# A change to a kernel

A Trainium2 kernel in raw Bass. Each change is traced through the code before it is run; then its result is given, and at the end why.

## The inputs

The reference program's inputs, by name, type and shape:

~~~text
x: float32 [1, 1024, 128]
cond_1024: float32 [1, 128]
ctx_1024: float32 [1, 6404, 128]
L0_xcond_q_mu: float32 [1, 1, 128]
L0_xcond_q_logsig: float32 [1, 1, 128]
L0_xcond_lnkv_g: float32 [128]
L0_xcond_lnkv_b: float32 [128]
L0_xcond_lnq_g: float32 [128]
L0_xcond_lnq_b: float32 [128]
L0_xcond_lnm_g: float32 [128]
L0_xcond_lnm_b: float32 [128]
L0_xcond_lnp_g: float32 [128]
L0_xcond_lnp_b: float32 [128]
L0_xcond_wk: float32 [128, 128]
L0_xcond_bk: float32 [128]
L0_xcond_wv: float32 [128, 128]
L0_xcond_bv: float32 [128]
L0_xcond_wq: float32 [128, 128]
L0_xcond_bq: float32 [128]
L0_xcond_wu: float32 [128, 128]
L0_xcond_bu: float32 [128]
L0_xcond_w1: float32 [128, 128]
L0_xcond_b1: float32 [128]
L0_xcond_w2: float32 [128, 128]
L0_xcond_b2: float32 [128]
L0_ffn_ln1_w: float32 [128]
L0_ffn_ln1_b: float32 [128]
L0_ffn_q_w: float32 [128, 128]
L0_ffn_q_b: float32 [128]
L0_ffn_k_w: float32 [128, 128]
L0_ffn_k_b: float32 [128]
L0_ffn_v_w: float32 [128, 128]
L0_ffn_v_b: float32 [128]
L0_ffn_o_w: float32 [128, 128]
L0_ffn_o_b: float32 [128]
L0_ffn_ln2_w: float32 [128]
L0_ffn_ln2_b: float32 [128]
L0_ffn_router_w: float32 [128, 16]
L0_ffn_fc1_w: float32 [16, 128, 512]
L0_ffn_fc1_b: float32 [16, 512]
L0_ffn_fc2_w: float32 [16, 512, 128]
L0_ffn_fc2_b: float32 [16, 128]
L1_xcond_ln1_w: float32 [128]
L1_xcond_ln1_b: float32 [128]
L1_xcond_ln2_w: float32 [128]
L1_xcond_ln2_b: float32 [128]
L1_xcond_Wq: float32 [1024, 128]
L1_xcond_Wkv: float32 [2048, 128]
L1_xcond_Wo: float32 [128, 1024]
L1_ffn_rW1: float32 [128, 256]
L1_ffn_rb1: float32 [256]
L1_ffn_rW2: float32 [256, 4]
L1_ffn_rb2: float32 [4]
L1_ffn_We1: float32 [4, 128, 512]
L1_ffn_be1: float32 [4, 512]
L1_ffn_We2: float32 [4, 512, 128]
L1_ffn_be2: float32 [4, 128]
~~~

## The kernel

This version passes the check below. Parts that the changes do not touch are left out, as marked.

~~~python
import concourse.bass as bass
from concourse import mybir
from contextlib import ExitStack
F32 = mybir.dt.float32
F32R = mybir.dt.float32r
BF16 = mybir.dt.bfloat16
U32 = mybir.dt.uint32
ALU = mybir.AluOpType
ACT = mybir.ActivationFunctionType
AX = mybir.AxisListType.X
ds = bass.ds
P = 128
D = 128
TOKENS = 1024
TT = TOKENS // P
# ... lines 16 to 27 left out
NG = H0 // GROUP
# ... lines 29 to 38 left out
assert CAP == P and REST0 % P == 0
# ... lines 40 to 62 left out
class Core:
    def __init__(self, nc, ctx):
        self.nc, self.ctx, self.signals, self.names = nc, ctx, {}, 0
        self.ps = ctx.enter_context(nc.psum_tensor("banks", [P, 8, 512], F32))
# ... lines 67 to 73 left out
    def col(self, name, n=0):
        at = sum(COL_N[:COLS.index(name)]) + n
        return self.cols[:, at:at + 1]
    def row(self, name, parts=P):
# ... lines 78 to 82 left out
def load_constants(k, A, before):
    loaded, made = k.sig("constants_loaded"), k.sig("constants_made")
    with k.nc.Block() as block:
# ... lines 86 to 93 left out
        def _(pool):
# ... lines 95 to 98 left out
            pool.affine_select(out=k.ident[:], in_=k.ident[:], compare_op=ALU.not_equal, fill=1.0, base=0,
# ... lines 100 to 130 left out
def transpose_rows(k, src, dst, gain=None, shift=None):
    turned, kept = k.sig("turned"), k.sig("turned_kept")
    with k.nc.Block() as block:
# ... lines 134 to 146 left out
        def _(act):
# ... lines 148 to 150 left out
            else:
                act.activation(dst[:, 512:1024], k.ps[:, 1, :], ACT.Identity, bias=shift,
                               scale=gain).then_inc(kept.sem, 1)
# ... lines 154 to 184 left out
def split_columns(k, v, bank, bias, scale, whole, high, low):
    keep(k, v, v.tensor_scalar(whole, bank, bias, scale, ALU.add, ALU.mult))
# ... lines 187 to 190 left out
def start_context(k, A, sp, pieces):
    whole = A["ctx_1024"][0, 0:CT * P, :].rearrange("(p t) d -> p t d", t=CT)
    short = A["ctx_1024"][0, CT * P:CTX, :].rearrange("(o p) d -> p o d", o=1)
    for n, (piece, parts, a, tiles) in enumerate(pieces):
        sp.dma_start(piece, whole[:, a:a + tiles, :] if a < CT else short) \
          .then_inc(k.sig(f"context_loaded_{n}").sem, 16)
def normalise_context(k, pieces):
# ... lines 198 to 201 left out
    with k.nc.Block() as block:
# ... lines 203 to 206 left out
        def _(v):
# ... lines 208 to 218 left out
            for n, (piece, parts, a, tiles) in enumerate(pieces):
# ... lines 220 to 232 left out
        def _(pool):
            for n, (piece, parts, a, tiles) in enumerate(pieces):
# ... lines 235 to 238 left out
        def _(act):
            for n, (piece, parts, a, tiles) in enumerate(pieces):
                act.wait_ge(shifted.sem, shifted.at(n + 1))
                for t in range(VECTOR if tiles > VECTOR else 0, tiles):
                    last = act.activation(piece[:, t, :], piece[:, t, :], ACT.Identity,
                                          bias=k.shift[0:parts, a + t:a + t + 1],
                                          scale=k.stat[0:parts, 2, a + t:a + t + 1])
# ... lines 246 to 249 left out
def slot_keys_values(k, rows, rest, k_high, k_low, values):
# ... lines 251 to 256 left out
    with ExitStack() as ctx:
# ... lines 258 to 264 left out
        with nc.Block() as block:
# ... lines 266 to 288 left out
            def turn(pe, i, r, tiles, parts):
# ... lines 290 to 330 left out
            def steps(engine, ahead, behind):
                ahead(engine, 0, 0, PREP, P)
                ahead(engine, 1, 1, PREP, P)
                behind(engine, 0, 0, PREP, P)
                with engine.Fori(1, N // 2) as m:
                    i = m * 2
                    ahead(engine, i, 0, PREP, P)
                    behind(engine, i - 1, 1, PREP, P)
                    ahead(engine, i + 1, 1, PREP, P)
                    behind(engine, i, 0, PREP, P)
                ahead(engine, None, 0, 1, REST)
# ... lines 342 to 347 left out
            def _(pe):
                steps(pe, turn, project)
# ... lines 350 to 372 left out
def slot_scores_and_updates(k, k_high, k_low, values, q_high, q_low, total, meanwhile):
# ... lines 374 to 378 left out
    with ExitStack() as ctx:
# ... lines 380 to 383 left out
        scores = [k.ps[:, bank:bank + 2, :] for bank in (0, 2, 6)]
# ... lines 385 to 397 left out
        with nc.Block() as block:
            @block.gpsimd
            def _(pool):
                def stage(i, r, parts):
                    if not early(i):
                        pool.wait_ge(scores_s.sem, scores_s.at(1 - RING) + i)
                    for n, source in enumerate((k_high, k_low)):
# ... lines 405 to 418 left out
                assert CT // RING * RING + RING > CT
# ... lines 420 to 425 left out
            def _(pe):
                def score(i, r):
# ... lines 428 to 430 left out
                    for c in range(2):
                        cols = slice(c * 512, (c + 1) * 512)
                        pe.matmul(scores[r][:, c, :], key[:, r, 0, :], q_high[:, cols], start=True, stop=False)
                        pe.matmul(scores[r][:, c, :], key[:, r, 1, :], q_high[:, cols], start=False, stop=False)
                        last = pe.matmul(scores[r][:, c, :], key[:, r, 0, :], q_low[:, cols], start=False, stop=True)
# ... lines 436 to 452 left out
            def _(v):
                def bound(i, r, parts):
                    v.wait_ge(scores_s.sem, scores_s.at(1) + i)
                    v.reduce_max(small[0:parts, r, 0:1], scores[r][0:parts].rearrange("p b c -> p (b c)"),
# ... lines 457 to 460 left out
                def invert(i, r, parts):
# ... lines 462 to 470 left out
                def step(i, r, parts):
# ... lines 472 to 475 left out
                    invert(*before, P)
# ... lines 477 to 481 left out
                invert(CT, CT % RING, REST)
                count(CT, CT % RING, REST)
            @block.scalar
            def _(act):
                def step(i, r, parts):
# ... lines 487 to 490 left out
                    act.activation(probs[0:parts, r, :], scores[r][0:parts].rearrange("p b c -> p (b c)"), ACT.Exp,
                                   bias=small[0:parts, r, 1:2], scale=SLOT_SCALE,
# ... lines 493 to 609 left out
def causal_parts(k, xaT, spare, context, queries_by_row, keys_by_row, values, zeros, mask, peaks, sent):
    nc = k.nc
    S = {name: k.sig("parts_" + name) for name in ("cleared", "laid", "projected", "whole", "high", "low", "zeroed")}
    scale = 0
    with nc.Block() as block:
        @block.gpsimd
        def _(pool):
# ... lines 617 to 625 left out
            pool.affine_select(out=mask[:], in_=mask[:], compare_op=ALU.is_ge, fill=NEG, base=0, pattern=[[-1, P]],
# ... lines 627 to 635 left out
        assert SQUARE[first:first + 3] == ["L0_ffn_q_w", "L0_ffn_k_w", "L0_ffn_v_w"]
# ... lines 637 to 646 left out
        def _(v):
            v.wait_ge(S["laid"].sem, S["laid"].at(3))
            for n, half in enumerate(halves):
                v.wait_ge(S["projected"].sem, S["projected"].at(4 * n + 4))
                for m, (whole, name) in enumerate(((context, "L0_ffn_q_b"), (spare, "L0_ffn_k_b"))):
# ... lines 652 to 657 left out
                for m, (whole, rows, high, low) in enumerate(((context, queries_by_row, HIGH, MIXED),
# ... lines 659 to 665 left out
        def _(act):
            act.wait_ge(S["laid"].sem, S["laid"].at(3))
            for n, half in enumerate(halves):
                for m, (whole, rows, other) in enumerate(((context, queries_by_row, OTHER),
# ... lines 670 to 678 left out
def causal_order():
    pieces = lambda a, b: [(x, min(b, (x // 512 + 1) * 512)) for x in [a] + [c for c in (512,) if a < c < b]]
    fills = [(t, a, b, pair) for t in range(TT) for a, b in pieces(0, (t + 1) * P) for pair in range(2)]
    scores = [[(j, a, b, pair) for a, b in pieces(0, TOKENS - j * P) for pair in range(2)] for j in range(TT)]
    order = [("queries", 0), ("keys", 0)] + [("fill", 0) + f for f in fills] + [("shift", 0)]
    for g in range(NG):
        ahead = [("queries", g + 1), ("keys", g + 1)] + [("fill", g + 1) + f for f in fills] if g + 1 < NG else []
        behind = []
        for j in range(TT):
            behind += [("score", g) + s for s in scores[j]]
            if j:
                behind.append(("add", g, j - 1))
        if g:
            ahead.insert(min(4, len(ahead)), ("back", g - 1))
        order += ahead[:2]
        ahead = ahead[2:]
        for entry in behind:
            order.append(entry)
            if entry[0] == "score" and ahead:
                order.append(ahead.pop(0))
        order += ahead
        if g + 1 < NG:
            order.append(("shift", g + 1))
        order += [("add", g, TT - 1), ("keep", g)]
    order.append(("back", NG - 1))
    return order
def causal_attention(k, xaT, spare, context, sent):
    nc = k.nc
    with ExitStack() as ctx:
# ... lines 708 to 726 left out
        order = causal_order()
        units = [unit for unit in order if unit[0] not in ("add", "keep")]
        place = {unit: n for n, unit in enumerate(units)}
        by_vector = [unit for unit in units if unit[0] in ("fill", "back")]
        by_scalar = [unit for unit in units if unit[0] not in ("fill", "back")]
        taken = {unit: ("taken_vector", n + 1) for n, unit in enumerate(by_vector)}
        taken.update({unit: ("taken_scalar", n + 1) for n, unit in enumerate(by_scalar)})
# ... lines 734 to 737 left out
        fills_of_group = sum(unit[:2] == ("fill", 0) for unit in units)
# ... lines 739 to 743 left out
        def slot(unit):
            return ring[place[unit] % SLOTS]
        def wait_taken(engine, unit):
            wait(engine, *taken[unit])
        def wait_made(engine, unit):
            wait(engine, "made", place[unit] + 1)
        with nc.Block() as block:
            @block.tensor
            def _(pe):
                def turn(unit, rows):
# ... lines 754 to 756 left out
                def fill(unit, g, t, a, b, pair):
# ... lines 758 to 780 left out
                for unit in order:
# ... lines 782 to 787 left out
                    if place[unit] >= SLOTS:
                        wait_taken(pe, units[place[unit] - SLOTS])
                    if kind == "queries":
                        turn(unit, lambda t: queries_by_row[:, t, group_columns(g), :].bitcast(F32)
                             .rearrange("p h c -> p (h c)"))
                    elif kind == "keys":
                        turn(unit, lambda t: keys_by_row[:, t, group_columns(g), :].bitcast(F32)
                             .rearrange("p h c -> p (h c)"))
                    elif kind == "fill":
                        wait_taken(pe, ("keys", g))
                        fill(unit, *unit[1:])
                    elif kind == "shift":
                        wait(pe, "negated", g + 1)
                        turn(unit, lambda t: queries_by_row[:, t, group_columns(g), :].bitcast(F32)
# ... lines 802 to 805 left out
                    elif kind == "back":
                        wait(pe, "kept", g + 1)
                        turn(unit, lambda t: out_sb[:, t * P:(t + 1) * P])
            @block.vector
            def _(v):
                def fill(unit, g, t, a, b, pair):
# ... lines 812 to 816 left out
                    if diagonal:
                        turn = 2 * t + pair
                        if turn >= 4:
                            wait(v, *taken["fill", g, t - 2, (t - 2) // 4 * 512, (t - 1) * P, pair])
                        for n in range(2):
                            last = v.tensor_tensor_reduce(
                                out=masked[:, 2 * (turn % 4) + n, :], in0=slot(unit)[:, n, whole:whole + P], in1=mask[:], scale=1.0,
# ... lines 824 to 826 left out
                def negate(g):
                    wait(v, *taken[by_vector[[n for n, u in enumerate(by_vector) if u[:2] == ("fill", g)][-1]]])
# ... lines 829 to 841 left out
                for unit in order:
                    if unit[0] == "fill":
                        fill(unit, *unit[1:])
# ... lines 845 to 850 left out
            def _(act):
# ... lines 852 to 855 left out
                def exponential(unit, g, j, a, b, pair):
# ... lines 857 to 859 left out
                    act.activation(probs[:, j % 3, heads(pair), a:b], slot(unit)[:, :, 0:b - a], ACT.Exp,
                                   scale=float(HD0) ** -0.5).then_inc(S["taken_scalar"].sem, 1)
# ... lines 862 to 874 left out
            def _(pool):
                for g in range(NG):
                    for j in range(TT):
                        wait(pool, "taken_scalar", first_score[g, j])
                        diagonal = probs[:, j % 3, :, 0:P]
                        pool.affine_select(out=diagonal, in_=diagonal, compare_op=ALU.is_ge, fill=0.0, base=0,
                                           pattern=[[0, GROUP], [1, P]],
                                           channel_multiplier=-1).then_inc(S["selected"].sem, 1)
def route(k, xt, xtT, router, weights, scatter, gather):
    nc = k.nc
    with ExitStack() as ctx:
# ... lines 886 to 888 left out
        place = sb("best_place", [P, TT, 8], U32)
# ... lines 890 to 893 left out
        before = sb("chosen_before", [P, TT + 1, 2 * E0])
# ... lines 895 to 903 left out
        with nc.Block() as block:
            @block.gpsimd
            def _(pool):
# ... lines 907 to 912 left out
                pool.affine_select(out=upper[:], in_=upper[:], compare_op=ALU.is_ge, fill=0.0, base=0,
# ... lines 914 to 922 left out
            def _(v):
                v.wait_ge(ready.sem, ready.at(TT))
                keep(k, v, v.tensor_copy(logits[:].rearrange("p t e -> p (t e)"), k.ps[:, 0, 0:TT * E0]))
                for t in range(TT):
                    keep(k, v, v.max(best[:, t, :], logits[:, t, :]))
                    keep(k, v, v.max_index(place[:, t, :], best[:, t, :], logits[:, t, :]))
                keep(k, v, v.tensor_copy(placef[:], place[:, :, 0:2]))
# ... lines 930 to 953 left out
        with nc.Block() as block:
# ... lines 955 to 961 left out
            def _(v):
                both = lambda tile: tile[:].rearrange("p t (n e) -> p t n e", n=2)
# ... lines 964 to 971 left out
                keep(k, v, v.reduce_sum(slot[:], both(product), axis=AX))
                keep(k, v, v.reduce_sum(kept[:], both(chosen), axis=AX))
# ... lines 974 to 976 left out
                keep(k, v, v.reduce_sum(weights[:], both(product), axis=AX))
# ... lines 978 to 991 left out
def sixteen_experts(k, A, xt, weights, scatter, gather, sent, back):
# ... lines 993 to 998 left out
    with ExitStack() as ctx:
# ... lines 1000 to 1077 left out
        def scalar_step(act, e, r, q):
# ... lines 1079 to 1081 left out
            for f in range(FB0):
                last = act.activation(hidden[:, r, f, :], k.ps[:, 4 + r, f * P:(f + 1) * P], ACT.Gelu,
                                      bias=k.cols[:, ds(e * FB0 + sum(COL_N[:-1]) + f, 1)])
# ... lines 1085 to 1162 left out
def dense_experts(k, A):
# ... lines 1164 to 1166 left out
    with ExitStack() as ctx:
# ... lines 1168 to 1179 left out
        place = sb("dense_place", [P, TT, 8], U32)
# ... lines 1181 to 1201 left out
        with nc.Block() as block:
# ... lines 1203 to 1222 left out
            def _(v):
# ... lines 1224 to 1229 left out
                for t in range(TT):
                    keep(k, v, v.max(best[:, t, :], logits[:, t, :]))
                    keep(k, v, v.max_index(place[:, t, :], best[:, t, :], logits[:, t, :]))
                keep(k, v, v.tensor_copy(placef[:], place[:, :, 0:2]))
# ... lines 1234 to 1250 left out
        with nc.Block() as block:
            @block.tensor
            def _(pe):
                for t in range(TT):
                    pe.transpose(k.ps[0:E1, t // 4, t % 4 * P:(t % 4 + 1) * P], probs[:, t, :],
                                 k.ident[:]).then_inc(S["down"].sem, 1)
            @block.vector
            def _(v):
                v.wait_ge(S["down"].sem, TT)
                keep(k, v, v.tensor_copy(weights_t[:].rearrange("e (b c) -> e b c", b=2), k.ps[0:E1, 0:2, :]))
        S["down"].total += TT
        def take_bias(v, rows):
            keep(k, v, v.tensor_tensor(k.x[:], k.x[:], rows, ALU.add))
        project_rows(k, weights_t, be2[:], take_bias)
        with nc.Block() as block:
            @block.tensor
            def _(pe):
                def up(e):
                    for f in range(FB1):
                        n = FB1 * e + f
                        if n >= 2:
                            pe.wait_ge(S["gelu"].sem, n - 1)
                        for c in range(2):
                            last = pe.matmul(k.ps[:, 2 * (f % 2) + c, :], w1[:, e, f * P:(f + 1) * P],
                                             y[:, c * 512:(c + 1) * 512], start=True, stop=True)
                        last.then_inc(S["up"].sem, 1)
                def down(e):
                    pe.wait_ge(S["gelu"].sem, FB1 * (e + 1))
                    if e >= 2:
                        pe.wait_ge(S["added"].sem, TT * (e - 1))
                    for t in range(TT):
                        for f in range(FB1):
                            last = pe.matmul(k.ps[:, 4 + 2 * (e % 2) + t // 4, t % 4 * P:(t % 4 + 1) * P],
                                             hidden[:, e % 2, f, t * P:(t + 1) * P], w2[:, e, f, :], start=f == 0,
                                             stop=f == FB1 - 1)
                        if t % 4 == 3:
                            last.then_inc(S["down"].sem, 1)
                up(0)
                for e in range(1, E1):
                    up(e)
                    down(e - 1)
                down(E1 - 1)
            @block.scalar
            def _(act):
                for e in range(E1):
                    for f in range(FB1):
                        act.wait_ge(S["up"].sem, FB1 * e + f + 1)
                        if e >= 2:
                            act.wait_ge(S["down"].sem, S["down"].at(2 * (e - 1)))
                        act.activation(hidden[:, e % 2, f, :].rearrange("p (b c) -> p b c", b=2),
                                       k.ps[:, 2 * (f % 2):2 * (f % 2) + 2, :], ACT.Gelu,
                                       bias=k.col("L1_ffn_be1", e * FB1 + f)).then_inc(S["gelu"].sem, 1)
            @block.vector
            def _(v):
                for e in range(E1):
                    for t in range(TT):
                        v.wait_ge(S["down"].sem, S["down"].at(2 * e + t // 4 + 1))
                        if e:
                            v.wait_ge(S["added"].sem, TT * (e - 1) + t + 1)
                        v.scalar_tensor_tensor(out=k.x[:, t, :],
                                               in0=k.ps[:, 4 + 2 * (e % 2) + t // 4, t % 4 * P:(t % 4 + 1) * P],
                                               scalar=probs[:, t, e:e + 1], in1=k.x[:, t, :], op0=ALU.mult,
                                               op1=ALU.add).then_inc(S["added"].sem, 1)
def latents_turned(k):
    with ExitStack() as ctx:
        normed = k.sb("latents_normed", [P, TT, D], ctx=ctx)
        layernorm_rows(k, k.x[:], normed[:])
        layernorm_rows(k, normed[:], normed[:])
        transpose_rows(k, normed, k.zT[:, LAT0:REST0], k.col("L1_xcond_ln2_w"), k.col("L1_xcond_ln2_b"))
    with k.nc.Block() as block:
        @block.vector
        def _(v):
            modulation, lat = k.stat[:, 0, 0:1], k.zT[:, LAT0:REST0]
            keep(k, v, v.tensor_scalar(modulation, k.col("cond_1024"), 1.0, None, ALU.add))
            keep(k, v, v.tensor_scalar(lat, lat, modulation, k.col("cond_1024"), ALU.mult, ALU.add))
            for part in (k.zT[:, 0:LAT0], k.zT[:, REST0:KEYS]):
                keep(k, v, v.tensor_scalar(part, part, k.col("L1_xcond_ln1_w"), k.col("L1_xcond_ln1_b"),
                                           ALU.mult, ALU.add))
PAIRS = H1 // 2
BLOCK = 4 * P
# ... lines 1331 to 1343 stand in the diff
        if b + 1 < BLOCKS:
            order.append(("produce", 0, b + 1, None, None))
        else:
            order.append(("produce", 1, 0, 0, 0))
        order += [("fill", 0, b, t) for t in range(TT)]
# ... lines 1349 to 1376 stand in the diff
            if s == 0:
                if g:
# ... lines 1379 to 1391 stand in the diff
    return order
def perceiver_attention(k, A, rows):
    nc = k.nc
    S = {name: k.sig("pair_" + name) for name in (
        "cleared", "weights_even", "weights_odd", "wo_even", "wo_odd", "made", "expd", "high", "low", "valued", "qhigh", "qlow", "shifted", "filled", "peaked",
        "largest", "negated", "added", "summed", "pooled", "denominated", "inverted", "evacuated", "scaled", "joined")}
    order = perceiver_order()
    ringed = ("queries", "produce", "scores", "shift", "denominators", "output")
    entries = [e for e in order if e[0] in ringed]
    place = {e: n for n, e in enumerate(entries)}
    number = {}
    for kind in ("queries", "scores", "shift", "denominators", "output", "add", "peak", "evacuate", "invert", "scale"):
        number.update({e: n + 1 for n, e in enumerate([e for e in order if e[0] == kind])})
    highs = {e: n + 1 for n, e in enumerate([e for e in order if e[0] == "produce" and e[1] is not None])}
    made_values = {e: n + 1 for n, e in enumerate([e for e in order if e[0] == "produce" and e[3] is not None])}
    keys_of = {e[1:3]: n for e, n in highs.items()}
    values_of = {e[3:5]: n for e, n in made_values.items()}
    fills = []
    for e in order:
        if e[0] == "fill":
            fills.append(e)
        elif e[0] == "scores" and e[4] is not None:
            fills.append(e[4])
    fill_number = {e: n for n, e in enumerate(fills)}
    by_pool = lambda i, c: c == 1
    sums = [e for e in order if e[0] == "sum"]
    sum_number = {e[1:]: n + 1 for n, e in enumerate([e for e in sums if not by_pool(*e[2:])])}
    pool_number = {e[1:]: n + 1 + (e[1] + 1 if e[2] else e[1])
                   for n, e in enumerate([e for e in sums if by_pool(*e[2:])])}
    def scored(g, i, c):
        return next_scores[g, i, c]
    next_scores = {e[1:4]: number[e] for e in entries if e[0] == "scores"}
    with ExitStack() as ctx:
        k_high = k.sb("pair_k_high", [P, RING1, BLOCK], F32R, ctx=ctx)
        k_low = k.sb("pair_k_low", [P, RING1, BLOCK], F32R, ctx=ctx)
        values = k.sb("pair_values", [P, 2, 4, P], ctx=ctx)
        q_high = [k.sb("pair_q_high", [P, TOKENS], F32R, ctx=ctx) for _ in range(2)]
        q_low = [k.sb("pair_q_low", [P, TOKENS], F32R, ctx=ctx) for _ in range(2)]
        q_shift = [k.sb("pair_q_shift", [P, TOKENS], F32R, ctx=ctx) for _ in range(2)]
        one_rows = k.sb("pair_one_rows", [P, P], F32R, ctx=ctx)
        probs = k.sb("pair_probs", [P, 2, 2, 2, 2, 512], ctx=ctx)
        total = k.sb("pair_total", [P, 2, 512], ctx=ctx)
        pooled = k.sb("pair_total_pool", [P, 3, 512], ctx=ctx)
        raw = k.sb("pair_output", [P, TOKENS], ctx=ctx)
        inverse = k.sb("pair_inverse", [P, TOKENS], ctx=ctx)
        peaks = k.sb("pair_peaks", [P, 2, TT, BLOCKS], ctx=ctx)
        peak = k.sb("pair_peak_columns", [P, P + TT], ctx=ctx)
        wq = k.sb("pair_wq", [P, 2, P], ctx=ctx)
        wk = k.sb("pair_wk", [P, 2, P], ctx=ctx)
        wv = k.sb("pair_wv", [P, 2, P], ctx=ctx)
        wo = k.sb("pair_wo", [P, 2, P], ctx=ctx)
        ring = [k.ps[:, 2 * n:2 * n + 2, :] for n in range(2)]
        out = k.ps[:, 4:6, :]
        latents = k.zT[:, LAT0:REST0]
        heads = (slice(0, HD1), slice(HD1, P))
        def wait(engine, name, n):
            if n > 0:
                engine.wait_ge(S[name].sem, n)
        def slot(e):
            return ring[place[e] % 2]
        def wait_made(engine, e):
            wait(engine, "made", place[e] + 1)
        def width(b):
            return min(BLOCK, KEYS - b * BLOCK)
        def key_columns(g, i):
            b = i // 4
            return (g * BLOCKS + b) % RING1, slice(i % 4 * P, i % 4 * P + (P if i < TILES else REST))
        def fill_banks(f):
            return out if f[1] == 0 and fill_number[f] % 2 else k.ps[:, 6:8, :]
        def fills_before(f):
            return fill_number[f] - (1 if f[1] else 2)
        def last_sum(g, i):
            return i // 2 * 2 + 1 if i < TILES else TILES
        def parts_of(i):
            return P if i < TILES else REST
        def probs_of(i):
            s = i // 2
            return probs[:, s % 2, i % 2]
        def before_last_step(g, i):
            s, n = i // 2 - 2, i % 2
            if s < 0:
                g, s = g - 1, s + STEPS1 + 1
# ... lines 1474 to 1485 left out
        with nc.Block() as block:
            @block.sync
            def _(sp):
                def load_first(g):
                    for tile, name, n, cols in ((wq, "wq", 2 * g, heads[0]), (wq, "wq", 2 * g + 1, heads[1]),
                                                (wk, "wk", g, slice(0, P)), (wv, "wv", g, slice(0, P))):
                        sp.dma_start(tile[:, g % 2, cols], A[name][n, :, cols]).then_inc(S[("weights_even", "weights_odd")[g % 2]].sem, 16)
                def load_last(g):
                    for n, head in enumerate(heads):
                        sp.dma_start(wo[head, g % 2, :], A["wo"][2 * g + n, head, :]).then_inc(S[("wo_even", "wo_odd")[g % 2]].sem, 16)
                for g in range(2):
                    load_first(g)
                    load_last(g)
                for g in range(2, PAIRS):
                    wait_made(sp, [e for e in made_values if e[3:5] == (g - 2, BLOCKS - 1)][0])
                    load_first(g)
                    wait_made(sp, ("output", g - 2))
                    load_last(g)
            @block.tensor
            def _(pe):
                LOADS = 4 * 16
                def wait_free(e):
                    n = place[e] - 2
                    if n < 0:
                        return
                    old = entries[n]
                    if old[0] == "queries":
                        wait(pe, "qlow", number[old])
                    elif old[0] == "produce":
                        if old in highs:
                            wait(pe, "low", highs[old])
                        if old in made_values:
                            wait(pe, "valued", made_values[old])
                    elif old[0] == "scores":
                        wait(pe, "expd", number[old])
                    elif old[0] == "shift":
                        wait(pe, "shifted", number[old])
                    elif old[0] == "denominators":
                        wait(pe, "denominated", number[old])
                    elif old[0] == "output":
                        wait(pe, "joined", number[old])
                def queries(e, g):
                    wait_free(e)
                    wait(pe, ("weights_even", "weights_odd")[g % 2], LOADS * (g // 2 + 1))
                    for c in range(2):
                        last = pe.matmul(slot(e)[:, c, :], wq[:, g % 2, :], latents[:, c * 512:(c + 1) * 512],
                                         start=True, stop=True)
                    last.then_inc(S["made"].sem, 1)
                def produce(e, kg, kb, vg, vb):
                    wait_free(e)
                    if kg is not None:
                        wait(pe, ("weights_even", "weights_odd")[kg % 2], LOADS * (kg // 2 + 1))
                        last = pe.matmul(slot(e)[:, 0, 0:width(kb)], wk[:, kg % 2, :],
                                         k.zT[:, kb * BLOCK:kb * BLOCK + width(kb)], start=True, stop=True)
                    if vg is not None:
                        wait(pe, ("weights_even", "weights_odd")[vg % 2], LOADS * (vg // 2 + 1))
                        for t in range(-(-width(vb) // P)):
                            a, n = vb * BLOCK + t * P, min(P, width(vb) - t * P)
                            last = pe.matmul(slot(e)[0:n, 1, t * P:(t + 1) * P], k.zT[:, a:a + n], wv[:, vg % 2, :],
                                             start=True, stop=True)
                    last.then_inc(S["made"].sem, 1)
                def fill(f, head):
                    g, b, t = f[1:]
                    if head == 0:
                        wait(pe, "qhigh", number["queries", g])
                        wait(pe, "high", keys_of[g, b])
                    wait(pe, "peaked", 2 * fills_before(f) + (head + 1 if g else 2))
                    pe.matmul(fill_banks(f)[:, head, 0:width(b)], q_high[g % 2][heads[head], t * P:(t + 1) * P],
                              k_high[heads[head], (g * BLOCKS + b) % RING1, 0:width(b)], start=True,
                              stop=True).then_inc(S["filled"].sem, 1)
                def scores(e, g, i, c, f):
                    wait_free(e)
                    if i == 0 and c == 0:
                        wait(pe, "qlow", number["queries", g])
                        wait(pe, "shifted", number["shift", g])
                    r, columns = key_columns(g, i)
                    if i % 4 == 0 and c == 0:
                        wait(pe, "low", keys_of[g, i // 4])
                    n = parts_of(i)
                    cols = slice(c * 512, (c + 1) * 512)
                    def product(head, m):
                        left = (one_rows[heads[head], 0:n], k_high[heads[head], r, columns],
                                k_low[heads[head], r, columns], k_high[heads[head], r, columns])[m]
                        right = (q_shift, q_high, q_high, q_low)[m][g % 2][heads[head], cols]
# ... lines 1570 to 1576 stand in the diff
                            fill(f, turn[1])
                        elif turn == final:
                            product(*turn).then_inc(S["made"].sem, 1)
                        else:
                            product(*turn)
                def add(e, g, i):
                    n = parts_of(i)
                    wait(pe, "expd", scored(g, i, 1))
                    if i % 4 == 0:
                        wait(pe, "valued", values_of[g, i // 4])
                    if i == 0:
                        wait(pe, "evacuated", g)
                        wait(pe, "peaked", 2 * fill_number["fill", 0, BLOCKS - 1, TT - 1] + 2)
                    for c in range(2):
                        for head in range(2):
                            last = pe.matmul(out[heads[head], c, :], values[0:n, (g * BLOCKS + i // 4) % 2, i % 4, heads[head]],
                                             probs_of(i)[0:n, c, head, :], start=i == 0, stop=i == TILES)
                    last.then_inc(S["added"].sem, 1)
                def shift(e, g):
                    wait_free(e)
                    wait(pe, "negated", number["peak", g])
                    for t in range(TT):
                        last = pe.transpose(slot(e)[:, t // 4, t % 4 * P:(t % 4 + 1) * P], peak[:, t:t + P], k.ident[:])
                    last.then_inc(S["made"].sem, 1)
                def denominators(e, g):
                    wait_free(e)
                    wait(pe, "summed", sum_number[g, TILES, 0])
                    wait(pe, "pooled", pool_number[g, TILES, 1])
                    for c, head, sums_ in ((0, 0, (total[:, 0],)), (0, 1, (total[:, 1], pooled[:, 0])),
                                           (1, 0, (pooled[:, 1],)), (1, 1, (pooled[:, 2],))):
                        for n, part in enumerate(sums_):
                            last = pe.matmul(slot(e)[heads[head], c, :], k.ones[:, 0:HD1], part, start=n == 0,
                                             stop=n == len(sums_) - 1)
                    last.then_inc(S["made"].sem, 1)
                def output(e, g):
                    wait_free(e)
                    wait(pe, "scaled", g + 1)
                    wait(pe, ("wo_even", "wo_odd")[g % 2], 2 * 16 * (g // 2 + 1))
                    for t in range(TT):
                        last = pe.matmul(slot(e)[:, t // 4, t % 4 * P:(t % 4 + 1) * P], raw[:, t * P:(t + 1) * P],
                                         wo[:, g % 2, :], start=True, stop=True)
                    last.then_inc(S["made"].sem, 1)
                for e in order:
                    if e[0] == "queries":
                        queries(e, *e[1:])
                    elif e[0] == "produce":
                        produce(e, *e[1:])
                    elif e[0] == "fill":
                        for head in range(2):
                            fill(e, head)
                    elif e[0] == "scores":
                        scores(e, *e[1:])
                    elif e[0] == "add":
                        add(e, *e[1:])
                    elif e[0] == "shift":
                        shift(e, *e[1:])
                    elif e[0] == "denominators":
                        denominators(e, *e[1:])
                    elif e[0] == "output":
                        output(e, *e[1:])
            @block.scalar
            def _(act):
                flat = lambda tile: tile.rearrange("p (b c) -> p b c", b=2)
                for e in order:
                    if e[0] == "queries":
                        wait_made(act, e)
                        act.activation(flat(q_high[e[1] % 2][:]), slot(e), ACT.Copy).then_inc(S["qhigh"].sem, 1)
                    elif e[0] == "produce":
                        kg, kb, vg, vb = e[1:]
                        wait_made(act, e)
                        if kg is not None:
                            act.activation(k_high[:, (kg * BLOCKS + kb) % RING1, 0:width(kb)], slot(e)[:, 0, 0:width(kb)],
                                           ACT.Copy).then_inc(S["high"].sem, 1)
                        if vg is not None:
                            whole = width(vb) // P
                            to = values[:, (vg * BLOCKS + vb) % 2].rearrange("p t d -> p (t d)")
                            if width(vb) % P:
                                act.activation(to[0:REST, whole * P:(whole + 1) * P],
                                               slot(e)[0:REST, 1, whole * P:(whole + 1) * P], ACT.Copy)
                            act.activation(to[:, 0:whole * P], slot(e)[:, 1, 0:whole * P],
                                           ACT.Copy).then_inc(S["valued"].sem, 1)
                    elif e[0] == "scores":
# ... lines 1659 to 1668 left out
                        act.activation(probs_of(i)[0:n, c], slot(e)[0:n], ACT.Exp,
                                       scale=1.0 / 8.0).then_inc(S["expd"].sem, 1)
# ... lines 1671 to 1685 left out
            def _(v):
                def read_fill(f):
# ... lines 1688 to 1693 left out
                    for head in range(2):
                        wait(v, "filled", 2 * fill_number[f] + head + 1)
                        if head == 0 and b == 0 and t == 0:
                            wait(v, "largest", g)
                        v.reduce_max(peaks[:, head, t, b:b + 1], fill_banks(f)[:, head, 0:width(b)],
                                     axis=AX).then_inc(S["peaked"].sem, 1)
                for e in order:
# ... lines 1701 to 1706 left out
                    elif e[0] == "produce":
                        kg, kb = e[1:3]
                        if kg is not None:
                            wait(v, "high", highs[e])
                            r = (kg * BLOCKS + kb) % RING1
                            v.tensor_tensor(k_low[:, r, 0:width(kb)], slot(e)[:, 0, 0:width(kb)],
                                            k_high[:, r, 0:width(kb)].bitcast(F32), ALU.subtract).then_inc(S["low"].sem, 1)
                    elif e[0] == "fill":
                        read_fill(e)
                    elif e[0] == "scores":
                        if e[4] is not None:
                            read_fill(e[4])
                    elif e[0] == "peak":
                        g = e[1]
                        wait(v, "peaked", 2 * fill_number["fill", g, BLOCKS - 1, TT - 1] + 2)
# ... lines 1722 to 1728 left out
                    elif e[0] == "sum" and not by_pool(*e[2:]):
# ... lines 1730 to 1739 left out
                        else:
                            wait(v, "summed", max(m for key, m in sum_number.items()
                                                  if key[0] == g and key[2] == c and key[1] < i))
                            both = slice(0, 1 if i % 2 else 2)
                            v.tensor_tensor(total[0:n, both], total[0:n, both], probs_of(i)[0:n, c, both],
                                            ALU.add).then_inc(S["summed"].sem, 1)
                    elif e[0] == "invert":
                        g, n = e[1:]
                        wait(v, "denominated", g + 1)
                        part = inverse[:, n * (TOKENS // CHUNKS):(n + 1) * (TOKENS // CHUNKS)]
# ... lines 1750 to 1759 left out
            def _(pool):
                for e in order:
                    if e[0] == "sum" and by_pool(*e[2:]):
# ... lines 1763 to 1781 left out
                    elif e[0] == "scale":
                        g = e[1]
                        wait(pool, "evacuated", g + 1)
                        wait(pool, "inverted", CHUNKS * (g + 1))
                        pool.tensor_tensor(raw[:], raw[:], inverse[:], ALU.mult).then_inc(S["scaled"].sem, 1)
def build(nc, A, out, stages=(1, 2, 3, 4)):
    with ExitStack() as ctx:
        k = Core(nc, ctx)
        k.cols = k.sb("column_parameters", [P, sum(COL_N)])
# ... lines 1791 to 1816 left out
def kernel(**inputs):
# ... lines 1818 to 1824 left out
    laid = {
        "x": a["x"],
        "ctx_1024": a["ctx_1024"],
        "cols": np.concatenate([a[name].reshape(n, P) for name, n in zip(COLS, COL_N)]).T,
# ... lines 1829 to 1856 left out
~~~

## The check

Each version is built for the chip and then run in the instruction-level simulator with its race detector on. The run must end, and the outputs must be finite and agree with the reference within bounds. A version can fail by a data race, a semaphore race, a deadlock, NaN or inf, wrong values, a read of memory that it has not written, or a refusal by the build. The simulator fills memory that was never written with NaN and refuses most reads of bytes that still belong to an earlier tile. The race detector takes semaphore waits and drains, with what follows from them, as order. Queue order serves between TensorE's matmuls and transposes, except in the row-tile case below; on another engine it does not order a compute instruction's write after an earlier compute instruction's read, whatever the distance. It also counts as data races, when nothing orders them, two engines on one PSUM bank and 32-partition quadrant, reads included; two matmuls from different row tiles of one tiling mode into one bank and quadrant; and two Pool instructions in which different Q7 cores both read or both write the same 16 partitions, the cores being counted from each operand's start partition. A wait on an engine's compute instruction covers its earlier compute instructions. Most reads of SBUF or PSUM bytes last written under another tensor's name are refused, padding included.

## Change 1, to the kernel above

~~~diff
--- before.py
+++ after.py
@@ -1331,13 +1331,18 @@
 BLOCKS = -(-KEYS // BLOCK)
 TILES = KEYS // P
 STEPS1 = TILES // 2
-RING1 = BLOCKS + 2
+RING1 = BLOCKS + 3
 assert TILES % 2 == 0 and STEPS1 == 2 * (BLOCKS - 1) + 1 and KEYS - TILES * P == REST
 CHUNKS = 8
-BOTH = ((("fill", 0), (1, 0), (0, 0), (1, 1), (0, 1), ("fill", 1), (0, 2), (1, 2), (0, 3), (1, 3)),
-        ((0, 0), (1, 0), ("fill", 0), (1, 1), (0, 1), (1, 2), (0, 2), ("fill", 1), (0, 3), (1, 3)),
-        ((0, 0), (1, 0), (0, 1), (1, 1), ("fill", 0), (1, 2), (0, 2), (1, 3), (0, 3), ("fill", 1)),
-        ((0, 0), (1, 0), (0, 1), (1, 1), (0, 2), (1, 2), ("fill", 0), (1, 3), (0, 3), ("fill", 1)))
+FIFTH = (16, 18, 20, 22)
+EXTRA = 12
+assert STEPS1 * 4 + len(FIFTH) == BLOCKS * TT
+PLACES = ((0, 0), (0, 3), (0, 3), (1, 4))
+def turns_of(place):
+    lanes = [[(head, m) for m in range(4)] for head in range(2)]
+    for head in range(2):
+        lanes[head].insert(place[head], ("fill", head))
+    return [turn for both in zip(*lanes) for turn in both]
 def perceiver_order():
     order = [("queries", 0), ("queries", 1), ("produce", 0, 0, None, None)]
     for b in range(BLOCKS):
@@ -1349,28 +1354,22 @@
     order += [("peak", 0), ("shift", 0)]
     for g in range(PAIRS):
         more, most = g + 1 < PAIRS, g + 2 < PAIRS
+        ahead = [("fill", g + 1, b, t) for b in range(BLOCKS) for t in range(TT)] if more else []
         for s in range(STEPS1 + 1):
             tiles = (2 * s, 2 * s + 1) if s < STEPS1 else (TILES,)
-            fills = []
-            if more and s < 2 * (BLOCKS - 2):
-                fills = [("fill", g + 1, s // 2, 4 * (s % 2) + n) for n in range(4)]
-            elif more and s < 2 * (BLOCKS - 1):
-                fills = [("fill", g + 1, BLOCKS - 2 + s % 2, t) for t in range(TT)]
             parts = [(i, c) for i in tiles for c in range(2)]
-            inside = len(fills) // 4
-            for n, (i, c) in enumerate(parts):
-                own = fills[n * inside:(n + 1) * inside] if inside else []
-                order.append(("scores", g, i, c, own[0] if own else None))
-                order += own[1:]
+            for i, c in parts:
+                order.append(("scores", g, i, c, ahead.pop(0) if ahead and s < STEPS1 else None))
+            if ahead and s in FIFTH:
+                order.append(ahead.pop(0))
             if s % 2 == 1 and s < 2 * (BLOCKS - 2):
-                order.append(("produce", g + 1 if more else None, s // 2 + 1, g, s // 2 + 1))
-            elif s == 2 * (BLOCKS - 2) and more:
-                order.append(("produce", g + 1, BLOCKS - 1, None, None))
+                order.append(("produce", g + 1 if more else None, s // 2 + (1 if s < EXTRA else 2), g, s // 2 + 1))
+            elif s == EXTRA and more:
+                order.append(("produce", g + 1, s // 2 + 1, None, None))
             elif s == 2 * (BLOCKS - 2) + 1:
                 order.append(("produce", None, None, g, BLOCKS - 1))
-            elif s == STEPS1 - 1 and more:
+            elif s == STEPS1 and more:
                 order += [("peak", g + 1), ("shift", g + 1)]
-            elif s == STEPS1 and more:
                 if most:
                     order.append(("queries", g + 2))
                 order.append(("produce", g + 2 if most else None, 0, g + 1, 0))
@@ -1379,13 +1378,14 @@
                     order += [("denominators", g - 1), ("add", g - 1, TILES), ("evacuate", g - 1)]
             else:
                 order += [("add", g, 2 * s - 2), ("add", g, 2 * s - 1)]
-            if s == 7 and g:
+            order += [("sum", g, i, c) for i, c in parts]
+            if 1 <= s <= CHUNKS and g:
+                order.append(("invert", g - 1, s - 1))
+            if s == CHUNKS and g:
+                order.append(("scale", g - 1))
+            if s == CHUNKS + 2 and g:
                 order.append(("output", g - 1))
-            order += [("sum", g, i, c) for i, c in parts]
-            if 1 <= s <= CHUNKS // 2 and g:
-                order += [("invert", g - 1, 2 * s - 2), ("invert", g - 1, 2 * s - 1)]
-            if s == CHUNKS // 2 and g:
-                order.append(("scale", g - 1))
+        assert not ahead
     g = PAIRS - 1
     order += [("denominators", g), ("add", g, TILES), ("evacuate", g)]
     order += [("invert", g, n) for n in range(CHUNKS)] + [("scale", g), ("output", g)]
@@ -1570,7 +1570,7 @@
                         return pe.matmul(slot(e)[0:n, head, :], left, right, start=m == 0, stop=m == 3)
                     turns = [(head, m) for m in range(4) for head in range(2)]
                     if f is not None:
-                        turns = BOTH[i % 2 * 2 + c]
+                        turns = turns_of(PLACES[i % 2 * 2 + c])
                     final = [turn for turn in turns if turn[0] != "fill"][-1]
                     for turn in turns:
                         if turn[0] == "fill":
~~~

### Trace

1. Hunks in order.
 - `RING1` goes from `BLOCKS + 2` to `BLOCKS + 3`, so `pair_k_high` and `pair_k_low` gain one 512-column slot each. `BOTH` becomes `PLACES` and `turns_of`. `FIFTH`, `EXTRA` and an assert are new.
 - Fills of group g+1 come from one list `ahead`: one per score entry, plus one standalone at steps 16, 18, 20 and 22. Key production runs one block earlier from step 12 on. `peak` and `shift` move from step `STEPS1 - 1` to `STEPS1`.
 - Sums move ahead of `invert`, `scale` and `output`. Inverts go one per step over steps 1 to 8, with scale at 8 and output at 10.
 - PE reads `turns_of(PLACES[...])`.

2. Space. Each extra slot is 512 × 4 = 2048 bytes, so the two tensors add 4096. BLOCKS is not printed. `STEPS1 = 2 * (BLOCKS - 1) + 1`, and a fifth fill at step 22 needs STEPS1 ≥ 23, so BLOCKS ≥ 12. At 12, this function's tensors are 61440 (keys) + 4096 + 24576 + 512 + 32768 + 4096 + 6144 + 4096 + 4096 + 768 + 544 + 4096 = 147232 bytes. `zT` adds about 24000. That is some 171000 of the roughly 208 KiB that the Trainium skill's SBUF page calls usable. `Core`'s other tensors are left out, so the whole total cannot be formed, but nothing visible is near the limit.

3. Does `ahead` run out? Its length is 8·BLOCKS. Consumption is 4·STEPS1 + 4 = 8·BLOCKS − 4 + 4. The new assert states the same, and `assert not ahead` holds when all four fifth steps exist. For g = PAIRS−1 the list is empty and every `e[4]` is None.

4. Are keys made before a fill asks for them?
 - Odd s below 12 makes block s//2+1: s=1→1, 11→6. Step 12 makes 7. Steps 13, 15, 17 and 19 make 8, 9, 10 and 11. In general the last odd step below 2(BLOCKS−2) is 2·BLOCKS−5, giving block BLOCKS−1, so each block is made once.
 - Fills through step 15 use block s//2: block 7 begins at step 14, made at 12. Step 16 takes fills 64–67 and 68. Step 17 takes 69–72, and 72 is block 9 (made at 15). Step 19 takes 78–81, needing block 10 from fill 80 (made at 17). Step 21 takes 87–90, needing block 11 from 88 (made at 19). Step 22 ends with 95.
 - With 13 blocks, fill 96 at step 23 needs block 12, made at 21. `wait(pe, "high", keys_of[g, b])` therefore always refers to an earlier entry.

5. Does early production overwrite live keys? The slot is `(g * BLOCKS + b) % RING1`, so producing (g+1, b) replaces (g, b−3). At step 13, block 8 replaces block 5, used in steps 10 and 11. At step 12, block 7 replaces 4, used in 8 and 9. At step 19, block 11 replaces 8, used in 16 and 17. At the group's end (g+2, 0) replaces (g, BLOCKS−3), finished at step 2·BLOCKS−5. Scalar's write follows `wait_made(act, e)` on a matmul later than those scores, and Vector's `k_low` write follows `wait(v, "high", highs[e])`. Both old tensors' PE reads are covered, since matmuls complete in program order. With the former ring of BLOCKS+2, block 8 at step 13 would have hit block 6, still in use, so the growth is needed and sufficient.

6. `turns_of`.
 - (0,0): f0, f1, (0,0), (1,0), … with final (1,3).
 - (0,3): f0, (1,0), (0,0), (1,1), (0,1), (1,2), (0,2), f1, (0,3), (1,3).
 - (1,4): (0,0), (1,0), f0, (1,1), (0,1), (1,2), (0,2), (1,3), (0,3), f1, with final (0,3).

 Each head keeps m = 0..3, so `start=m == 0, stop=m == 3` frames the chain. Head 0's fill precedes head 1's, so the key and query waits inside `if head == 0` serve both. `final` is the last product, and its `made` increment covers all eight.

7. Do the heads' row tiles meet in a bank? Products of head h go to `slot(e)[0:n, head, :]`, and fills to bank 6 + head. Head 0 reads partitions 0–63 and head 1 reads 64–127, in separate banks for every ordering above.

8. Fill bank reuse. For g ≥ 1, `2 * fills_before(f) + head + 1` with `fill_number − 1` demands Vector's read of the same head of the previous fill. The list `fills` collects standalone and embedded fills in `order`, exactly as Vector walks `order` through `read_fill`. At the 0→1 boundary, fill 8·BLOCKS waits for fill 8·BLOCKS−1, which covers 8·BLOCKS−2, the earlier user of banks 6–7. The standalone fifth fill after a (1,4) tile obeys the same wait.

9. Could the new order form a cycle? PE in step s+1 waits for a peak read that Vector reaches after step s's sums. Those need `expd` of step s, already issued on PE. Act's reuse of a probs half concerns the tiles of step s−2, whose adds come in step s−1 and sums at the end of s−2. Act's and Vector's hidden waits there are left out, but the relative order of scores, adds and sums has not changed.

10. The move of peak and shift. At step STEPS1 the ring order is scores(TILES,0), scores(TILES,1), shift, queries, produce. `wait_free` looks back two in `entries`: shift waits for `expd` of the first tail score, produce waits for `shifted`, and the next group's first score waits for `qlow` (or for the entry there when no queries exist). Peak itself waits for the last fill, which `ahead` finished by step STEPS1−1. q_shift[(g+1)%2] was last read by group g−1. The next group's first score waits for `shifted`. `queries(g+2)` overwrites q_high[g%2] only after its own `made`, behind group g's scores, while group g+1's fills use the other half.

11. Values timing is unchanged: vb = s//2+1, then BLOCKS−1 at 2(BLOCKS−2)+1. The weight reload keyed on `e[3:5] == (g - 2, BLOCKS - 1)` still finds one entry. Step 12's entry has vg None, hence only `low` is waited for in `wait_free`.

12. Inverts. Vector does chunks 0–7 at steps 1–8. Pool's scale waits for `CHUNKS * (g + 1)` increments that precede it in order. PE's output at step 10 waits `scaled` = g+1. Pool reaches scale after step 8's sums, needing nothing from step 10. `raw` is next evacuated at the following group's step 0, after output in PE order. The wo reload waits for `made` of output g−2 at step 10 of group g−1, and sp's next `load_first` is only needed at that group's end. The last group's tail is untouched.

13. Weighing. The riskiest new access is the key write one block early over a ring slot. `RING1 = BLOCKS + 3` with `wait_made(act, e)` closes it. No fault has turned up. What remains is the unprinted space total, the block count, and hidden waits tied to the moved peak and output. The forecast is that the version will pass.

Verdict before the run: it passes the check (chance of passing: 87 in 100).

### Result

The version passed the check. It also gave the right result on a Trainium2 chip.

## Why change 1 passed

A near version deadlocked:

~~~text
DeadlockException: Deadlock detected!
simulate(): machine quiescent with 8 timeline(s) still parked — deadlock:
  Core 0: PE waits for ACT, ACT waits for PE.
  The program has branches, so an instruction said to be still to come may never run.
  Core 0: PE is stuck at I-9036 (EventSemaphore, just before kernel.py:1552): pair_high (Sem194) is 26 and must be >= 27. ACT I-25265 (Activation, kernel.py:1647) would add 1, but comes 2 instructions after I-25262, where ACT is stuck; 93 more instructions would add to it.
[cut]
~~~

From that version to this one:

~~~diff
--- before.py
+++ after.py
@@ -1332,8 +1332,9 @@
 TILES = KEYS // P
 STEPS1 = TILES // 2
-RING1 = BLOCKS + 2
+RING1 = BLOCKS + 3
 assert TILES % 2 == 0 and STEPS1 == 2 * (BLOCKS - 1) + 1 and KEYS - TILES * P == REST
 CHUNKS = 8
-FIFTH = (20, 22, 24, 26)
+FIFTH = (16, 18, 20, 22)
+EXTRA = 12
 assert STEPS1 * 4 + len(FIFTH) == BLOCKS * TT
 PLACES = ((0, 0), (0, 3), (0, 3), (1, 4))
@@ -1363,7 +1364,7 @@
                 order.append(ahead.pop(0))
             if s % 2 == 1 and s < 2 * (BLOCKS - 2):
-                order.append(("produce", g + 1 if more else None, s // 2 + 1, g, s // 2 + 1))
-            elif s == 2 * (BLOCKS - 2) and more:
-                order.append(("produce", g + 1, BLOCKS - 1, None, None))
+                order.append(("produce", g + 1 if more else None, s // 2 + (1 if s < EXTRA else 2), g, s // 2 + 1))
+            elif s == EXTRA and more:
+                order.append(("produce", g + 1, s // 2 + 1, None, None))
             elif s == 2 * (BLOCKS - 2) + 1:
                 order.append(("produce", None, None, g, BLOCKS - 1))
~~~

The easiest place to break is a fill that asks for a key block whose matmul stands later in PE's own queue. `fill` does `wait(pe, "high", keys_of[g, b])`, and Scalar adds to `pair_high` only after that block's "produce" entry.

In the near version blocks 1 to 13 are each made at the end of step 2b−1, just before fills that, at four a step, start at step 2b. Its first extra fill, at step 20, takes fill 84. Step 21 then takes 85–88, and 88 opens block 11, which is made only after step 21's scores. The message fits: 26 + 1 + 93 gives 120 `pair_high` increments, and with 15 blocks the block (1, 11) is number 27. PE waits for 27 while ACT, likely, waits for `made` of the score holding that fill.

Here `s // 2 + (1 if s < EXTRA else 2)`, with the extra entry at step 12, makes block 7 at step 12 and blocks 8–14 at steps 13–25. Block 9 is ready after step 15 for fill 72 at 17; block 11 after 19 for fill 88 at 21; block 14 after 25 for fill 112 at 27. `FIFTH = (16, 18, 20, 22)` starts after the lead. The deciding rule comes from the code: a wait must not need work queued behind it on the same engine.

The trace in hindsight. Step 4 decided it: its block-by-block count is right and closes the fault the near version had.

Step 5 is false in "block 6, still in use, so the growth is needed": block 6 covers tiles 24–27, whose scores in steps 12 and 13 all precede the entry at the end of step 13. By the printed order `BLOCKS + 2` would also hold (not run). Step 13 repeats this by crediting `RING1 = BLOCKS + 3` with closing the riskiest access; the real risk is step 4's.

Step 2's sum is right for 12 blocks, but the message gives 15, so this function's tensors come to 159712 bytes. Step 1's "Sums move ahead of `invert`, `scale` and `output`" is true only of `output`: the removed lines already put the sums before `invert` and `scale`. Steps 2 and 9 rested partly on left-out lines; the pass settles the space and the cycle doubt.

To carry over. When consumers in a fixed order are pulled ahead, count for each of them the step in which its input is produced, including the position inside that step, because a PE wait on work that PE itself issues later is a deadlock.
